# A change to a kernel

A Trainium2 kernel in raw Bass. Each change is traced through the code before it is run; then its result is given, and at the end why.

## The kernel

This version passes the check below.

~~~python
from contextlib import ExitStack
import concourse.bass as bass
from concourse import mybir
from concourse.alu_op_type import AluOpType as ALU
FP32 = mybir.dt.float32
BF16 = mybir.dt.bfloat16
FP16 = mybir.dt.float16
INT32 = mybir.dt.int32
ACT = mybir.ActivationFunctionType
AX = mybir.AxisListType
P = 128
BIG = 1.0e30
LN_EPS = 1e-5
COS_EPS = 1e-4
ROUND_H = 1.5 * 2.0 ** 12
SCALE_L = 2.0 ** 12
SCALE_V = 2.0 ** 8
V_LIMIT = 2.0 ** 6
EXPONENT = 0x7F800000
FP16_MAX = 65504.0
SCALE_QK = 2.0 ** 6
class Chain:
    def __init__(self, engine, semaphore, base=0):
        self.engine, self.semaphore, self.base, self.count = engine, semaphore, base, 0
    def step(self, instruction):
        instruction.then_inc(self.semaphore, 1)
        self.count += 1
        self.engine.wait_ge(self.semaphore, self.base + self.count)
def build_program(nc, a, out):
    x_d, adj_d = a["x"], a["adj"]
    N = x_d.shape[0]
    NT = N // P
    CH = 512
    NCH = N // CH
    TPC = CH // P
    HID = a["L0_ffn_W1"].shape[1]
    KB = HID // P
    NE = a["L0_ffn_Wg"].shape[1]
    HALF = 64
    NGATE = 3
    NRING = 4
    with ExitStack() as ctx:
        def sb(name, shape, dtype=FP32):
            return ctx.enter_context(nc.sbuf_tensor(name, shape, dtype))
        def sem(name):
            return ctx.enter_context(nc.semaphore(name))
        X = sb("X", [P, NT, P])
        FV = sb("FV", [P, NT, P + 2])
        F = FV[:, :, 0:P]
        FT = sb("FT", [P, N + HALF])
        MASK = sb("MASK", [P, NT, N], BF16)
        MASKT = sb("MASKT", [P, NT, N], BF16)
        identity = sb("identity", [P, P])
        identity_b = sb("identity_b", [P, P], BF16)
        ones = sb("ones", [P, P])
        rank = sb("rank", [P, NE])
        WT = sb("WT", [P, 2, P])
        W1 = sb("W1", [P, HID])
        b1 = sb("b1", [P, KB])
        Wg = sb("Wg", [P, KB, NE])
        bg = sb("bg", [P, NE])
        Wfc = sb("Wfc", [P, P])
        w_att = sb("w_att", [P, 2])
        b_att = sb("b_att", [P, 2])
        bfc = sb("bfc", [P, P])
        watt = sb("watt", [P, 2, P])
        batt = sb("batt", [P, 1])
        stats = sb("stats", [P, NT, 6])
        meanvar = sb("meanvar", [P, NT, 2])
        var = sb("var", [P, NT])
        std = sb("std", [P, NT])
        rstd = sb("rstd", [P, NT])
        newton = sb("newton", [P, NT])
        empty = sb("empty", [P, TPC])
        den = sb("den", [P, TPC])
        rden = sb("rden", [P, TPC])
        wrow = sb("wrow", [P, TPC])
        s_src = sb("s_src", [P, NT])
        s_dst = sb("s_dst", [P, NT])
        s_max = sb("s_max", [P, NT])
        s_shift = sb("s_shift", [P, NT])
        lg = sb("lg", [P, NE]); nmx = sb("nmx", [P, 1]); ex = sb("ex", [P, NE]); se = sb("se", [P, 1])
        rs = sb("rs", [P, 1]); pr = sb("pr", [P, NE]); pm = sb("pm", [P, 1]); cand = sb("cand", [P, NE])
        cm = sb("cm", [P, 1]); wsel = sb("wsel", [P, NE])
        WORK = 10752
        work = sb("work", [P, WORK])
        def region(at, words, pattern=None, **sizes):
            view = work[:, at:at + words]
            return view.rearrange(pattern, **sizes) if pattern else view
        QKT = [region(w * N, N).bitcast(FP16).rearrange("p (w n) -> p w n", w=2) for w in range(2)]
        adj_rows = [work[:, 2 * N + s * N:3 * N + s * N].bitcast(INT32) for s in range(2)]
        QK = region(4 * N, 2 * CH, "p (t w d) -> p t w d", t=TPC, w=2)
        Wraw = region(4 * N + 2 * CH, 2 * P, "p (w d) -> p w d", w=2)
        RING = 3 * N + CH
        arg = [FT[:, CH * k:CH * (k + 1)] for k in range(NRING)]
        E = [region(RING + CH * k, CH) for k in range(NRING)]
        HT = [region(0, KB * CH, "p (k n) -> p k n", k=KB),
              FV[:].rearrange("p t d -> p (t d)")[:, 0:KB * CH].rearrange("p (k n) -> p k n", k=KB)]
        Wd = region(N, KB * NE * P, "p (k e c) -> p k e c", k=KB, e=NE)
        YB = region(3 * N, NE * P, "p (e c) -> p e c", e=NE)
        YW = region(3 * N + NE * P, NE * P, "p (e c) -> p e c", e=NE)
        bd = region(3 * N + 2 * NE * P, NE * P, "p (e c) -> p e c", e=NE)
        H2V = region(0, NT * (P + 2), "p (t d) -> p t d", t=NT)
        H2 = H2V[:, :, 0:P]
        s_row = region(NT * (P + 2), N)
        scratch = region(2 * N + HALF, N // 2).bitcast(BF16)
        diag = region(3 * N, CH, "p (t d) -> p t d", t=TPC)
        HH = region(0, N)
        SMALL = N
        c_, hc, sig_i = (region(SMALL + 2 * k, 2) for k in range(3))
        h_low = region(SMALL + 6, 1).bitcast(FP16)
        rounding = region(SMALL + 8, 3)
        h_sums = region(SMALL + 14, 3)
        h_steps = region(SMALL + 18, 4).bitcast(FP16).rearrange("p (q s) -> p q s", q=2)
        Z = region(SMALL + 24, 16, "p (q s) -> p q s", q=2)
        v_max = region(SMALL + 46, 1)
        v_pow = region(SMALL + 47, 1)
        v_inv = region(SMALL + 48, 1)
        result = region(3 * N, N, "p (c t d) -> p c t d", c=NCH, t=TPC)
        mask_words = MASK[:, 0:3, :].rearrange("p t n -> p (t n)").bitcast(FP32)
        U = mask_words[:, 0:NGATE * P].rearrange("p (g d) -> p g d", g=NGATE)
        V = mask_words[:, NGATE * P:2 * NGATE * P].rearrange("p (g d) -> p g d", g=NGATE)
        bias_rows = mask_words[:, 2 * NGATE * P:3 * NGATE * P].rearrange("p (g d) -> p g d", g=NGATE)
        gate_bias = mask_words[0:1, 2 * NGATE * P:3 * NGATE * P].rearrange("p (g d) -> p g d", g=NGATE)
        Vres = mask_words[:, 3 * NGATE * P:4 * NGATE * P].rearrange("p (g d) -> p g d", g=NGATE)
        Vparts = mask_words[:, 4 * NGATE * P:5 * NGATE * P].bitcast(FP16).rearrange("p (g s d) -> p g s d", g=NGATE, s=2)
        VH_AT = 5 * NGATE * P
        Vlow = mask_words[:, VH_AT:VH_AT + NGATE * P // 2].bitcast(FP16).rearrange("p (g d) -> p g d", g=NGATE)
        psum = ctx.enter_context(nc.psum_tensor("psum", [P, 8, CH], FP32))
        def bank(k):
            return psum[:, k, :]
        def heads(c):
            return psum[:, 4 + 2 * (c % 2):6 + 2 * (c % 2), 0:2 * (P + 1)].rearrange("p b (s d) -> p b s d", d=P + 1)
        def bank_rows(k):
            return psum[:, k, :].rearrange("p (t d) -> p t d", d=P)
        x_loaded, wqk_loaded = sem("x_loaded"), sem("wqk_loaded")
        adj_loaded = [sem("adj_loaded_even"), sem("adj_loaded_odd")]
        ffn_loaded, gat_loaded, wd_loaded, rec_loaded = sem("ffn_loaded"), sem("gat_loaded"), sem("wd_loaded"), sem("rec_loaded")
        zeroed, constants = sem("zeroed"), sem("constants")
        dve_chain, norm_chain = sem("dve_chain"), sem("norm_chain")
        g0_stats = sem("g0_stats")
        norm_ready, norm_root = sem("norm_ready"), sem("norm_root")
        var_ready, std_ready = sem("var_ready"), sem("std_ready")
        f_ready = sem("f_ready")
        wt_transposed, wt_copied = sem("wt_transposed"), sem("wt_copied")
        ft_transposed, ft_copied = sem("ft_transposed"), sem("ft_copied")
        qk_ready, qk_squared, qk_scaled = sem("qk_ready"), sem("qk_squared"), sem("qk_scaled")
        qk_transposed, upper_ready, lower_ready = sem("qk_transposed"), sem("upper_ready"), sem("lower_ready")
        mask_rows, mask_transposed = sem("mask_rows"), sem("mask_transposed")
        mask_copied = sem("mask_copied")
        g = []
        for layer in range(2):
            g.append({name: sem(f"g{layer}_{name}") for name in (
                "s_ready", "arg_ready", "e_ready", "e_used", "rows_added", "chain", "diag_ready", "shift_row_ready")})
        ht_ready, ht_gelu = sem("ht_ready"), sem("ht_gelu")
        y_ready, y_taken, lg_ready, ex_ready = sem("y_ready"), sem("y_taken"), sem("lg_ready"), sem("ex_ready")
        x_chain, x_stats = sem("x_chain"), sem("x_stats")
        h2_ready, h2_taken = sem("h2_ready"), sem("h2_taken")
        w_chain, w_ready, scol_ready = sem("w_chain"), sem("w_ready"), sem("scol_ready")
        srow_ready, srow_copied, mask_free = sem("srow_ready"), sem("srow_copied"), sem("mask_free")
        bias_zeroed, rec_start = sem("bias_zeroed"), sem("rec_start")
        i_summed, g_summed, o_summed = sem("i_summed"), sem("g_summed"), sem("o_summed")
        i_ready, g_ready, o_ready, tanh_ready = sem("i_ready"), sem("g_ready"), sem("o_ready"), sem("tanh_ready")
        o_negated, h_ready, low_ready = sem("o_negated"), sem("h_ready"), sem("low_ready")
        state_ready, hc_ready = sem("state_ready"), sem("hc_ready")
        out_transposed, result_ready, stored = sem("out_transposed"), sem("result_ready"), sem("stored")
        block = ctx.enter_context(nc.Block())
        @block.sync
        def _(sp):
            sp.dma_start(X[:], x_d.rearrange("(t p) d -> p t d", p=P)).then_inc(x_loaded, 16)
            for pair, base in (("Wq", 0), ("Wk", 1)):
                sp.dma_start(Wraw[:, base, :], a[f"L0_gnn_{pair}"]).then_inc(wqk_loaded, 16)
            adj_pairs = adj_d.rearrange("(b s p) n -> b s p n", s=2, p=P)
            with sp.Fori(0, NT // 2) as b:
                for s in range(2):
                    sp.wait_ge(mask_rows, 2 * b + s + 1)
                    sp.dma_start(adj_rows[s], adj_pairs[bass.ds(b, 1), s, :, :].rearrange("b p n -> p (b n)")).then_inc(adj_loaded[s], 16)
            sp.wait_ge(g[0]["rows_added"], NCH + 1)
            for k in range(KB):
                sp.dma_start(Wd[:, k, :, :], a["L0_ffn_Wd"][:, k * P:(k + 1) * P, :].rearrange("e p c -> p e c")).then_inc(wd_loaded, 16)
            sp.dma_start(bd, a["L0_ffn_bd"].rearrange("(o e) c -> o e c", o=1).to_broadcast([P, NE, P])).then_inc(wd_loaded, 16)
            sp.wait_ge(bias_zeroed, 1)
            for k, name in enumerate(("i", "c", "o")):
                sp.dma_start(U[:, k, :], a[f"L1_ffn_U_{name}"]).then_inc(rec_loaded, 16)
                sp.dma_start(V[:, k, :], a[f"L1_ffn_V_{name}"]).then_inc(rec_loaded, 16)
                sp.dma_start(gate_bias[:, k, :], a[f"L1_ffn_b_{name}"].rearrange("(o d) -> o d", o=1)).then_inc(rec_loaded, 16)
            out_chunks = out.rearrange("(c t p) d -> c p t d", p=P, t=TPC)
            for c in range(NCH):
                sp.wait_ge(result_ready, c + 1)
                sp.dma_start(out_chunks[c], result[:, c, :, :]).then_inc(stored, 16)
            sp.wait_ge(stored, 16 * NCH)
        @block.gpsimd
        def _(pool):
            pool.memset(identity[:], 1.0).then_inc(zeroed, 1)
            pool.memset(identity_b[:], 1.0).then_inc(zeroed, 1)
            pool.memset(ones[:], 1.0).then_inc(constants, 1)
            for e in range(NE):
                pool.memset(rank[:, e:e + 1], float(NE - e)).then_inc(constants, 1)
            pool.memset(FV[:, :, P:P + 1], 1.0).then_inc(constants, 1)
            pool.wait_ge(zeroed, 2)
            for m in (identity, identity_b):
                pool.affine_select(out=m[:], in_=m[:], compare_op=ALU.is_equal, fill=0.0, base=0,
                                   pattern=[[-1, P]], channel_multiplier=1).then_inc(constants, 1)
        @block.tensor
        def _(pe):
            pe.wait_ge(constants, NE + 4)
            pe.wait_ge(wqk_loaded, 32)
            for w in range(2):
                last = nc.tensor.transpose(bank_rows(0)[:, w, :], Wraw[:, w, :], identity[:])
            last.then_inc(wt_transposed, 1)
            pe.wait_ge(wt_copied, 1)
            def transpose_rows(n, chunks, b0=0):
                for c in chunks:
                    pe.wait_ge(f_ready, n * NCH + c + 1)
                    if c >= 2:
                        pe.wait_ge(ft_copied, n * NCH + c - 1)
                    for t in range(TPC):
                        last = nc.tensor.transpose(bank_rows(b0 + c % 2)[:, t, :], F[:, TPC * c + t, :], identity[:])
                    last.then_inc(ft_transposed, 1)
            transpose_rows(0, range(NCH))
            pe.wait_ge(ft_copied, NCH)
            def transpose_mask(it):
                b0 = 4 * (it % 2)
                pe.wait_ge(mask_rows, it + 3)
                pe.wait_ge(mask_copied, it + 1)
                into = psum[:, b0:b0 + 2, :].rearrange("p b n -> p (b n)").bitcast(BF16)
                for j in range(NT):
                    last = nc.tensor.transpose(
                        into[:, j * P:(j + 1) * P],
                        MASK[:, it, j * P:(j + 1) * P], identity_b[:])
                last.then_inc(mask_transposed, 1)
            for c in range(NCH):
                pe.wait_ge(qk_scaled, c + 1)
                for t in range(TPC):
                    last = nc.tensor.matmul(psum[:, 2 + t // 2, (t % 2) * 2 * P:(t % 2 + 1) * 2 * P],
                                            FT[:, (TPC * c + t) * P:(TPC * c + t + 1) * P],
                                            WT[:].rearrange("p w d -> p (w d)"), start=True, stop=True)
                last.then_inc(qk_ready, 1)
                for it in range(max(c * TPC - 2, 0), c * TPC + 2):
                    transpose_mask(it)
                pe.wait_ge(qk_scaled, c + 2)
                pe.wait_ge(upper_ready, c + 1)
                pe.wait_ge(lower_ready, c + 1)
                for w in range(2):
                    for t in range(TPC):
                        last = nc.tensor.transpose(bank_rows(6 + w)[:, t, :], QK[:, t, w, :], identity[:])
                last.then_inc(qk_transposed, 1)
            transpose_mask(NT - 2)
            transpose_mask(NT - 1)
            pe.wait_ge(upper_ready, NCH + 1)
            pe.wait_ge(lower_ready, NCH + 1)
            pe.wait_ge(mask_copied, NT + 2)
            def attend(s, c, values, ahead):
                for j in range(NT):
                    ahead(j)
                    pe.wait_ge(s["e_ready"], c * NT + j + 1)
                    if j == 0 and c >= 2:
                        pe.wait_ge(s["rows_added"], c)
                    for t in range(TPC):
                        last = nc.tensor.matmul(heads(c)[:, t // 2, t % 2, :], E[j % NRING][:, t * P:(t + 1) * P],
                                                values[:, j, 0:P + 1], start=j == 0 and t % 2 == 0, stop=j == NT - 1,
                                                skip_group_check=True)
                    last.then_inc(s["e_used"], 1)
            s = g[0]
            def score(c, j):
                pe.wait_ge(s["arg_ready"], c * NT + j + 1)
                for q_part, k_part in ((0, 1), (1, 0), (0, 0)):
                    last = nc.tensor.matmul(bank(j % NRING), QKT[q_part][:, 0, j * P:(j + 1) * P],
                                            QKT[k_part][:, 1, bass.ds(c * CH, CH)],
                                            start=q_part < k_part, stop=q_part == k_part)
                last.then_inc(s["s_ready"], 1)
            def scores_ahead(c, last_chunk=False):
                def ahead(j):
                    if j + 2 < NT:
                        score(c, j + 2)
                    elif not last_chunk:
                        score(c + 1, j + 2 - NT)
                return ahead
            score(0, 0)
            score(0, 1)
            for c in range(NCH):
                attend(s, c, FV, scores_ahead(c, last_chunk=c == NCH - 1))
            def hidden(c):
                for k in range(KB):
                    pe.wait_ge(ht_gelu, c * KB + k + 1)
                    nc.tensor.matmul(bank(6 + k % 2), W1[:, k * P:(k + 1) * P], FT[:, c * CH:(c + 1) * CH],
                                     start=True, stop=True).then_inc(ht_ready, 1)
            transpose_rows(1, range(NCH))
            pe.wait_ge(ffn_loaded, 64)
            pe.wait_ge(ft_copied, 2 * NCH)
            hidden(0)
            pe.wait_ge(wd_loaded, 16 * (KB + 1))
            for c in range(NCH):
                for t in range(TPC):
                    pe.wait_ge(y_taken, c * TPC + t + 1)
                    b0 = 3 * (t % 2)
                    for k in range(KB):
                        if t == 0:
                            pe.wait_ge(ht_gelu, c * KB + k + 3)
                        lhsT = HT[c % 2][:, k, t * P:(t + 1) * P]
                        nc.tensor.matmul(bank(b0 + 2)[:, 0:NE], lhsT, Wg[:, k, :], start=k == 0, stop=k == KB - 1)
                        for half in range(2):
                            last = nc.tensor.matmul(
                                bank(b0 + half), lhsT,
                                Wd[:, k, half * NE // 2:(half + 1) * NE // 2, :].rearrange("p e c -> p (e c)"),
                                start=k == 0, stop=k == KB - 1)
                    last.then_inc(y_ready, 1)
                    if t == 1 and c + 1 < NCH:
                        hidden(c + 1)
            pe.wait_ge(y_taken, NT + 2)
            transpose_rows(2, range(2))
            pe.wait_ge(w_ready, 1)
            for c in range(NCH):
                pe.wait_ge(ft_copied, 2 * NCH + c + 1)
                if c >= 2:
                    pe.wait_ge(srow_copied, c - 1)
                nc.tensor.matmul(bank(4 + c % 2), watt[:, 1, :], FT[:, c * CH:(c + 1) * CH],
                                 start=True, stop=True).then_inc(srow_ready, 1)
                if c < 2:
                    transpose_rows(2, (c + 2,))
            for c in range(NCH):
                if c >= 2:
                    pe.wait_ge(h2_taken, c - 1)
                for t in range(TPC):
                    i = TPC * c + t
                    last = nc.tensor.matmul(bank_rows(2 + c % 2)[:, t, :], FT[:, i * P:(i + 1) * P], Wfc[:],
                                            start=True, stop=True)
                last.then_inc(h2_ready, 1)
                for t in range(TPC):
                    i = TPC * c + t
                    last = nc.tensor.matmul(bank(6)[:, 2 * i:2 * i + 2], FT[:, i * P:(i + 1) * P], w_att[:],
                                            start=True, stop=True)
            last.then_inc(scol_ready, 1)
            pe.wait_ge(h2_taken, NCH)
            s = g[1]
            def shift_row(c):
                pe.wait_ge(s["diag_ready"], c + 1)
                nc.tensor.matmul(psum[:, bass.ds(c, 1), :].rearrange("p o n -> p (o n)"), ones[:],
                                 diag.rearrange("p t d -> p (t d)"), start=True, stop=True).then_inc(s["shift_row_ready"], 1)
            def shift_ahead(c):
                def ahead(j):
                    if j == NT - 2 and c + 1 < NCH:
                        shift_row(c + 1)
                return ahead
            shift_row(0)
            for c in range(NCH):
                attend(s, c, H2V, shift_ahead(c))
            def keep_busy(b, times):
                for part in range(times):
                    nc.tensor.matmul(bank(b)[:, HALF:CH], identity_b[:], MASKT[:, part % NGATE, 0:CH - HALF],
                                     start=False, stop=False, skip_group_check=True)
            keep_busy(1, 28)
            transpose_rows(3, range(2), b0=6)
            def gate_biases(k, gate):
                nc.tensor.matmul(bank(NGATE * k + gate)[:, 0:HALF], bias_rows[:, gate, :], ones[:, 0:HALF],
                                 start=True, stop=False, skip_group_check=True)
            def gate_inputs(k, gate, at):
                nc.tensor.matmul(bank(NGATE * k + gate)[:, 0:HALF], U[:, gate, :], FT[:, at:at + HALF],
                                 start=False, stop=False, skip_group_check=True)
            pe.wait_ge(rec_start, 1)
            pe.wait_ge(ft_copied, 3 * NCH + 1)
            for gate in range(NGATE):
                gate_biases(0, gate)
                gate_inputs(0, gate, 0)
            transpose_rows(3, range(2, NCH), b0=6)
            pe.wait_ge(ft_copied, 4 * NCH)
            for t in range(N):
                    k, col, q = t // HALF % 2, t % HALF, t % 2
                    def gate_sum(gate, summed):
                        into = bank(NGATE * k + gate)[:, col:col + 1]
                        for part in range(1, -1, -1):
                            nc.tensor.matmul(into, Vparts[:, gate, part, :], h_steps[:, q, 2:3],
                                             start=False, stop=False, skip_group_check=True)
                        if gate == 0:
                            pe.wait_ge(low_ready, t + 1)
                        nc.tensor.matmul(into, Vlow[:, gate, :], h_low[:, q:q + 1],
                                         start=False, stop=True, skip_group_check=True).then_inc(summed, 1)
                    pe.wait_ge(h_ready, t + 1)
                    gate_sum(0, i_summed)
                    gate_sum(1, g_summed)
                    gate_sum(2, o_summed)
                    keep_busy(NGATE * (1 - k) + 2, NGATE - col % 2 if 56 <= col < 62 else NGATE)
                    if t - col + HALF < N and col in (56, 58, 60):
                        gate_biases(1 - k, (col - 56) // 2)
                    if t - col + HALF < N and col in (57, 59, 61):
                        gate_inputs(1 - k, (col - 56) // 2, t - col + HALF)
            pe.wait_ge(state_ready, 2 * N)
            for c in range(NCH):
                if c >= 2:
                    pe.wait_ge(result_ready, c - 1)
                for t in range(TPC):
                    at = (TPC * c + t) * P
                    last = nc.tensor.transpose(bank_rows(c % 2)[:, t, :], HH[:, at:at + P], identity[:])
                last.then_inc(out_transposed, 1)
        @block.scalar
        def _(act):
            act.dma_start(W1[:], a["L0_ffn_W1"]).then_inc(ffn_loaded, 16)
            act.dma_start(b1[:], a["L0_ffn_b1"].rearrange("(k p) -> p k", p=P),
                          allow_slow_non_contiguous=True).then_inc(ffn_loaded, 16)
            act.dma_start(Wg[:], a["L0_ffn_Wg"].rearrange("(k p) e -> p k e", p=P)).then_inc(ffn_loaded, 16)
            act.dma_start(bg[:], a["L0_ffn_bg"].rearrange("(o e) -> o e", o=1).to_broadcast([P, NE])).then_inc(ffn_loaded, 16)
            act.dma_start(Wfc[:], a["L1_gnn_W_fc"]).then_inc(gat_loaded, 16)
            act.dma_start(bfc[:], a["L1_gnn_b_fc"].rearrange("(o d) -> o d", o=1).to_broadcast([P, P])).then_inc(gat_loaded, 16)
            for w in range(2):
                act.dma_start(watt[:, w, :], a["L1_gnn_w_att"].rearrange("(w o d) -> w o d", w=2, o=1)[w].to_broadcast([P, P])).then_inc(gat_loaded, 16)
            act.dma_start(batt[:], a["L1_gnn_b_att"].rearrange("(o d) -> o d", o=1).to_broadcast([P, 1])).then_inc(gat_loaded, 16)
            roots = [0]
            def root(n):
                roots[0] += 1
                act.wait_ge(var_ready, roots[0])
                nc.scalar.activation(std[:, 0:n], var[:, 0:n], ACT.Sqrt).then_inc(std_ready, 1)
            def copy_ft(n, b0=0):
                for c in range(NCH):
                    act.wait_ge(ft_transposed, n * NCH + c + 1)
                    nc.scalar.copy(FT[:, c * CH:(c + 1) * CH], bank(b0 + c % 2)).then_inc(ft_copied, 1)
            act.wait_ge(wt_transposed, 1)
            nc.scalar.copy(WT[:].rearrange("p w d -> p (w d)"), bank(0)[:, 0:2 * P]).then_inc(wt_copied, 1)
            root(NT)
            copy_ft(0)
            act.sem_inc(mask_copied, 2)
            act.sem_inc(upper_ready, 1)
            def copy_mask(c, m):
                it, b0 = c * TPC + m, 4 * (m % 2)
                act.wait_ge(mask_transposed, it + 1)
                nc.scalar.copy(MASKT[:, :, bass.ds(it * P, P)],
                               psum[:, b0:b0 + 2, :].rearrange("p b n -> p (b n)").bitcast(BF16)
                               .rearrange("p (j i) -> p j i", i=P)).then_inc(mask_copied, 1)
            def norms(c, first):
                act.wait_ge(qk_ready, c + 1)
                act.wait_ge(qk_transposed, c + 1)
                nc.scalar.activation(QK.rearrange("p t w d -> p (t w d)"), psum[:, 2:4, :].rearrange("p b n -> p (b n)"),
                                     ACT.Square).then_inc(qk_squared, 1)
                if not first:
                    copy_mask(c, -2)
                    copy_mask(c, -1)
                act.wait_ge(norm_ready, c + 1)
                nc.scalar.activation(std[:, 0:2 * TPC], var[:, 0:2 * TPC], ACT.Sqrt).then_inc(norm_root, 1)
                copy_mask(c, 0)
                copy_mask(c, 1)
                act.wait_ge(qk_transposed, c + 2)
                nc.scalar.copy(QKT[0][:, :, bass.ds(c * CH, CH)], psum[:, 6:8, :]).then_inc(upper_ready, 1)
            norms(0, True)
            with act.Fori(1, NCH) as c:
                norms(c, False)
            copy_mask(NCH, -2)
            copy_mask(NCH, -1)
            def exps(s, scale):
                for c in range(NCH):
                    for j in range(NT):
                        act.wait_ge(s["arg_ready"], c * NT + j + 1 + NRING)
                        if c * NT + j >= NRING:
                            act.wait_ge(s["e_used"], c * NT + j + 1 - NRING)
                        nc.scalar.activation(E[j % NRING], arg[j % NRING], ACT.Exp, scale=scale).then_inc(s["e_ready"], 1)
            nc.scalar.preload_act_table(ACT.Exp)
            exps(g[0], 1.0 / SCALE_QK ** 2)
            root(NT)
            nc.scalar.preload_act_table(ACT.Gelu)
            act.sem_inc(ht_gelu, 2)
            copy_ft(1)
            act.wait_ge(ffn_loaded, 64)
            def gelus(c):
                nc.scalar.preload_act_table(ACT.Gelu)
                if c >= 2:
                    act.wait_ge(y_ready, (c - 1) * TPC)
                for k in range(KB):
                    act.wait_ge(ht_ready, c * KB + k + 1)
                    nc.scalar.activation(HT[c % 2][:, k, :], bank(6 + k % 2), ACT.Gelu, bias=b1[:, k:k + 1]).then_inc(ht_gelu, 1)
                nc.scalar.preload_act_table(ACT.Exp)
            gelus(0)
            for c in range(NCH):
                for t in range(TPC):
                    if t == 1 and c + 1 < NCH:
                        gelus(c + 1)
                    act.wait_ge(lg_ready, c * TPC + t + 1)
                    nc.scalar.activation(ex[:], lg[:], ACT.Exp, bias=nmx[:], accum_out=se[:]).then_inc(ex_ready, 1)
            root(NT)
            nc.scalar.preload_act_table(ACT.Exp)
            for c in range(NCH):
                act.wait_ge(ft_transposed, 2 * NCH + c + 1)
                nc.scalar.copy(FT[:, c * CH:(c + 1) * CH], bank(c % 2)).then_inc(ft_copied, 1)
                act.wait_ge(srow_ready, c + 1)
                nc.scalar.activation(s_row[:, c * CH:(c + 1) * CH], bank(4 + c % 2), ACT.Identity,
                                     bias=b_att[:, 1:2]).then_inc(srow_copied, 1)
            exps(g[1], 1.0)
            root(NT)
            nc.scalar.preload_act_table(ACT.Sigmoid)
            copy_ft(3, b0=6)
            for t in range(N):
                    k, col, q = t // HALF % 2, t % HALF, slice(t % 2, t % 2 + 1)
                    act.wait_ge(i_summed, t + 1)
                    nc.scalar.activation(sig_i[:, q], bank(NGATE * k)[:, col:col + 1], ACT.Sigmoid, scale=1.0 / SCALE_V).then_inc(i_ready, 1)
                    act.wait_ge(g_summed, t + 1)
                    nc.scalar.activation(bank(6 + t % 2)[:, 0:1], bank(NGATE * k + 1)[:, col:col + 1], ACT.Tanh, scale=1.0 / SCALE_V).then_inc(g_ready, 1)
                    act.wait_ge(o_summed, t + 1)
                    nc.scalar.activation(Z[:, t % 2, 3:8:4], bank(NGATE * k + 2)[:, col:col + 1].to_broadcast([P, 2]),
                                         ACT.Sigmoid, scale=1.0 / SCALE_V).then_inc(o_ready, 1)
                    act.wait_ge(g_ready, t + 1)
                    act.wait_ge(hc_ready, t + 1)
                    nc.scalar.activation(Z[:, t % 2, 0:3:2], bank(6 + t % 2)[:, 0:1].to_broadcast([P, 2]), ACT.Tanh,
                                         bias=hc[:, q], scale=sig_i[:, q]).then_inc(tanh_ready, 1)
        @block.vector
        def _(dve):
            v = nc.vector
            chain = Chain(dve, dve_chain)
            roots = [0]
            def inverse_root(link, n, gain=1.0):
                link.step(v.reciprocal(rstd[:, 0:n], std[:, 0:n]))
                link.step(v.tensor_tensor(newton[:, 0:n], rstd[:, 0:n], rstd[:, 0:n], ALU.mult))
                link.step(v.tensor_tensor(newton[:, 0:n], newton[:, 0:n], var[:, 0:n], ALU.mult))
                link.step(v.tensor_scalar(newton[:, 0:n], newton[:, 0:n], -0.5 * gain, 1.5 * gain, ALU.mult, ALU.add))
                link.step(v.tensor_tensor(rstd[:, 0:n], rstd[:, 0:n], newton[:, 0:n], ALU.mult))
            def statistics(rows):
                for t in rows:
                    last = v.bn_stats(stats[:, t, :], X[:, t, :])
                    if t == rows[-1]:
                        chain.step(last)
            def layernorm(rows):
                statistics(rows)
                for t in range(NT):
                    last = v.bn_aggr(meanvar[:, t, :], stats[:, t, :])
                chain.step(last)
                v.tensor_scalar(var[:], meanvar[:, :, 1], LN_EPS, None, ALU.add).then_inc(var_ready, 1)
                roots[0] += 1
                dve.wait_ge(std_ready, roots[0])
                inverse_root(chain, NT)
                for t in range(NT):
                    last = v.tensor_scalar(F[:, t, :], X[:, t, :], meanvar[:, t, 0:1], rstd[:, t:t + 1],
                                           ALU.subtract, ALU.mult)
                    if t % TPC == TPC - 1:
                        last.then_inc(f_ready, 1)
            def make_mask(c, m):
                dve.wait_ge(adj_loaded[m % 2], 16 * (2 * c + m // 2 + 1))
                v.tensor_scalar(MASK[:, bass.ds(c * TPC + m, 1), :].rearrange("p o n -> p (o n)"), adj_rows[m % 2],
                                0.0, -BIG, ALU.is_le, ALU.mult).then_inc(mask_rows, 1)
            dve.sem_inc(mask_rows, 2)
            dve.wait_ge(x_loaded, 16)
            layernorm(range(NT))
            make_mask(0, 0)
            make_mask(0, 1)
            dve.sem_inc(lower_ready, 1)
            dve.sem_inc(qk_scaled, 1)
            dve.sem_inc(qk_transposed, 1)
            def normalise(c, ahead):
                link = Chain(dve, norm_chain, c * 6)
                dve.wait_ge(qk_squared, c + 1)
                n = 2 * TPC
                link.step(v.tensor_reduce(var[:, 0:n], QK.rearrange("p t w d -> p (t w) d"), AX.X, ALU.add))
                v.tensor_scalar(var[:, 0:n], var[:, 0:n], COS_EPS * COS_EPS, None, ALU.max).then_inc(norm_ready, 1)
                make_mask(c, 2)
                dve.wait_ge(norm_root, c + 1)
                inverse_root(link, n, SCALE_QK)
                v.tensor_tensor(QK.rearrange("p t w d -> p (t w) d"),
                                psum[:, 2:4, :].rearrange("p b (w d) -> p (b w) d", d=P),
                                rstd[:, 0:n].unsqueeze(2).to_broadcast([P, n, P]), ALU.mult).then_inc(qk_scaled, 1)
                make_mask(c, 3)
                dve.wait_ge(upper_ready, c + 2)
                v.tensor_tensor(QKT[1][:, :, bass.ds(c * CH, CH)], psum[:, 6:8, :],
                                QKT[0][:, :, bass.ds(c * CH, CH)], ALU.subtract).then_inc(lower_ready, 1)
                if ahead == 4:
                    make_mask(c, 4)
                    make_mask(c, 5)
            with dve.Fori(0, NCH - 1) as c:
                normalise(c, 4)
            normalise(NCH - 1, 2)
            def attend(s, c, first, mask_score, weigh_sums, add_rows, steps, ahead=lambda c, j: None):
                for j in range(NT):
                    if j >= NRING or not first:
                        dve.wait_ge(s["e_ready"], c * NT + j + 1 - NRING)
                    mask_score(c, j)
                    if not first:
                        if j == 8:
                            weigh_sums(s, c - 1, steps)
                        if j == 9:
                            add_rows(s, c - 1)
                    ahead(c, j)
            def sums_of(c):
                return heads(c)[:, :, :, P]
            def pairs(tile):
                return tile[:].rearrange("p (b s) -> p b s", s=2)
            def tile_of(rows, t):
                return rows[:, bass.ds(t, 1), :].rearrange("p o d -> p (o d)")
            def x_row(c, t):
                return tile_of(X, c * TPC + t)
            def add_output(s, c):
                for t in range(TPC):
                    last = v.scalar_tensor_tensor(x_row(c, t), heads(c)[:, t // 2, t % 2, 0:P], rden[:, t:t + 1],
                                                  x_row(c, t), ALU.mult, ALU.add)
                last.then_inc(s["rows_added"], 1)
            def open_graph(s):
                dve.sem_inc(s["arg_ready"], NRING)
                dve.sem_inc(s["rows_added"], 1)
            def close_graph(s, weigh_sums, steps):
                weigh_sums(s, NCH - 1, steps)
                add_output(s, NCH - 1)
                dve.wait_ge(s["rows_added"], NCH + 1)
            s = g[0]
            open_graph(s)
            def mask_score_0(c, j):
                dve.wait_ge(s["s_ready"], c * NT + j + 1)
                v.scalar_tensor_tensor(arg[j % NRING], bank(j % NRING), -SCALE_QK ** 2,
                                       MASKT[:, j:j + 1, bass.ds(c * CH, CH)].rearrange("p o n -> p (o n)"),
                                       ALU.add, ALU.min).then_inc(s["arg_ready"], 1)
            def weigh_sums_0(s, c, steps):
                link = Chain(dve, s["chain"], c * steps)
                dve.wait_ge(s["e_used"], (c + 1) * NT)
                link.step(v.tensor_scalar(pairs(empty), sums_of(c), 0.0, None, ALU.is_equal))
                link.step(v.tensor_tensor(pairs(den), sums_of(c), pairs(empty), ALU.add))
                link.step(v.reciprocal(rden[:], den[:]))
                link.step(v.tensor_scalar(wrow[:], empty[:], 0.5, 0.5, ALU.mult, ALU.add))
                link.step(v.tensor_scalar(rden[:], rden[:], 0.5, None, ALU.mult))
                for t in range(TPC):
                    last = v.scalar_tensor_tensor(x_row(c, t), F[:, c * TPC + t, :],
                                                  wrow[:, t:t + 1], x_row(c, t), ALU.mult, ALU.add)
                link.step(last)
                assert link.count == steps
            def statistics_0(c, j):
                if c >= 1 and j == 10:
                    link = Chain(dve, g0_stats, c - 1)
                    dve.wait_ge(s["rows_added"], c + 1)
                    for t in range(TPC):
                        last = v.bn_stats(tile_of(stats, c * TPC + t - TPC), tile_of(X, c * TPC + t - TPC))
                    link.step(last)
            for c in range(NCH):
                attend(s, c, c == 0, mask_score_0, weigh_sums_0, add_output, 6, statistics_0)
            close_graph(s, weigh_sums_0, 6)
            layernorm(range(NT - TPC, NT))
            dve.sem_inc(y_taken, 2)
            dve.wait_ge(gat_loaded, 80)
            link = Chain(dve, w_chain)
            for w in range(2):
                link.step(v.tensor_tensor_reduce(YB[:, 0, :], Wfc[:], watt[:, w, :], 1.0, 0.0, ALU.mult, ALU.add,
                                                 w_att[:, w:w + 1]))
                link.step(v.tensor_tensor_reduce(YB[:, 0, :], bfc[:], watt[:, w, :], 1.0, 0.0, ALU.mult, ALU.add,
                                                 b_att[:, w:w + 1]))
            v.tensor_copy(watt[:, 1, :], w_att[:, 1:2].to_broadcast([P, P])).then_inc(w_ready, 1)
            dve.wait_ge(ffn_loaded, 64)
            dve.wait_ge(wd_loaded, 16 * (KB + 1))
            with dve.Fori(0, NCH) as c:
                for t in range(TPC):
                    b0 = 3 * (t % 2)
                    link = Chain(dve, x_chain, (c * TPC + t) * 10)
                    dve.wait_ge(y_ready, c * TPC + t + 1)
                    link.step(v.tensor_tensor(lg[:], bank(b0 + 2)[:, 0:NE], bg[:], ALU.add))
                    v.tensor_reduce(nmx[:], lg[:], AX.X, ALU.max, negate=True).then_inc(lg_ready, 1)
                    link.step(v.tensor_tensor(YB, psum[:, b0:b0 + 2, :].rearrange("p b (e c) -> p (b e) c", c=P), bd, ALU.add))
                    dve.wait_ge(ex_ready, c * TPC + t + 1)
                    link.step(v.reciprocal(rs[:], se[:]))
                    link.step(v.tensor_scalar(pr[:], ex[:], rs[:], None, ALU.mult))
                    link.step(v.tensor_reduce(pm[:], pr[:], AX.X, ALU.max))
                    link.step(v.scalar_tensor_tensor(cand[:], pr[:], pm[:], rank[:], ALU.is_equal, ALU.mult))
                    link.step(v.tensor_reduce(cm[:], cand[:], AX.X, ALU.max))
                    link.step(v.scalar_tensor_tensor(wsel[:], cand[:], cm[:], pr[:], ALU.is_equal, ALU.mult))
                    link.step(v.tensor_tensor(YW, YB, wsel[:].unsqueeze(2).to_broadcast([P, NE, P]), ALU.mult))
                    link.step(v.tensor_reduce(YB[:, 0, :], YW.rearrange("p e c -> p c e"), AX.X, ALU.add))
                    row = X[:, bass.ds(c * TPC + t, 1), :].rearrange("p o d -> p (o d)")
                    v.tensor_tensor(row, row, YB[:, 0, :], ALU.add).then_inc(y_taken, 1)
                    dve.wait_ge(y_taken, c * TPC + t + 3)
                    v.bn_stats(tile_of(stats, c * TPC + t), row).then_inc(x_stats, 1)
            dve.wait_ge(y_taken, NT + 2)
            dve.wait_ge(x_stats, NT)
            layernorm(())
            for c in range(NCH):
                dve.wait_ge(h2_ready, c + 1)
                if c == 0:
                    v.memset(H2V[:, :, P:P + 1], 1.0)
                v.tensor_tensor(H2[:, c * TPC:(c + 1) * TPC, :], bank_rows(2 + c % 2),
                                bfc[:].unsqueeze(1).to_broadcast([P, TPC, P]), ALU.add).then_inc(h2_taken, 1)
            dve.wait_ge(scol_ready, 1)
            s_cols = bank(6)[:, 0:2 * NT].rearrange("p (t w) -> p w t", w=2)
            chain.step(v.tensor_scalar(s_dst[:], s_cols[:, 1, :], b_att[:, 1:2], None, ALU.add))
            chain.step(v.tensor_scalar(s_src[:], s_cols[:, 0, :], b_att[:, 0:1], batt[:], ALU.add, ALU.add))
            dve.wait_ge(srow_copied, NCH)
            def largest(t):
                if t >= 1:
                    dve.wait_ge(mask_free, t)
                v.tensor_tensor_reduce(scratch, s_row, MASK[:, t, :], 1.0, -3.0e38, ALU.add, ALU.max,
                                       s_max[:, t:t + 1]).then_inc(mask_free, 1)
            def shifts(c):
                here = slice(c * TPC, (c + 1) * TPC)
                dve.wait_ge(mask_free, (c + 1) * TPC)
                chain.step(v.tensor_tensor(s_max[:, here], s_max[:, here], s_src[:, here], ALU.add))
                chain.step(v.tensor_tensor(s_shift[:, here], s_src[:, here], s_max[:, here], ALU.subtract))
                if c >= 1:
                    dve.wait_ge(s["shift_row_ready"], c)
                v.tensor_tensor(diag, identity[:].unsqueeze(1).to_broadcast([P, TPC, P]),
                                s_shift[:, here].unsqueeze(2).to_broadcast([P, TPC, P]),
                                ALU.mult).then_inc(s["diag_ready"], 1)
            def shifts_ahead(c, j):
                if c + 1 < NCH and j in (2, 5, 9, 11):
                    largest((c + 1) * TPC + (2, 5, 9, 11).index(j))
                if c + 1 < NCH and j == 12:
                    shifts(c + 1)
                if c + 2 == NCH and j == 13:
                    dve.wait_ge(mask_free, NT)
                    v.memset(bias_rows, 0.0).then_inc(bias_zeroed, 1)
                if c >= 1 and j == 13:
                    dve.wait_ge(s["rows_added"], c + 1)
                    statistics(range((c - 1) * TPC, c * TPC))
            s = g[1]
            open_graph(s)
            for t in range(TPC):
                largest(t)
            shifts(0)
            def mask_score_1(c, j):
                if j == 0:
                    dve.wait_ge(s["shift_row_ready"], c + 1)
                v.scalar_tensor_tensor(arg[j % NRING], bank(c), s_dst[:, j:j + 1], MASKT[:, j, c * CH:(c + 1) * CH],
                                       ALU.add, ALU.add).then_inc(s["arg_ready"], 1)
            def weigh_sums_1(s, c, steps):
                link = Chain(dve, s["chain"], c * steps)
                dve.wait_ge(s["e_used"], (c + 1) * NT)
                link.step(v.reciprocal(pairs(rden), sums_of(c)))
            for c in range(NCH):
                attend(s, c, c == 0, mask_score_1, weigh_sums_1, add_output, 1, shifts_ahead)
            dve.wait_ge(rec_loaded, 16 * 3 * NGATE)
            chain.step(v.tensor_reduce(v_max, V.rearrange("p g d -> p (g d)"), AX.X, ALU.max, apply_absolute_value=True))
            chain.step(v.tensor_scalar(v_max, v_max, 1.0 / V_LIMIT, 1.0, ALU.mult, ALU.max))
            chain.step(v.tensor_scalar(v_pow.bitcast(INT32), v_max.bitcast(INT32), EXPONENT, None, ALU.bitwise_and))
            chain.step(v.reciprocal(v_inv, v_pow))
            chain.step(v.tensor_scalar(Vres, V, v_inv, SCALE_V, ALU.mult, ALU.mult))
            chain.step(v.tensor_copy(Vparts[:, :, 0, :], Vres))
            chain.step(v.tensor_tensor(Vres, Vres, Vparts[:, :, 0, :], ALU.subtract))
            chain.step(v.tensor_copy(Vparts[:, :, 1, :], Vres))
            chain.step(v.tensor_scalar(Vres, V, SCALE_V / SCALE_L, FP16_MAX, ALU.mult, ALU.min))
            chain.step(v.tensor_scalar(Vlow, Vres, -FP16_MAX, None, ALU.max))
            chain.step(v.tensor_scalar(gate_bias, gate_bias, SCALE_V, None, ALU.mult))
            v.tensor_scalar(U, U, SCALE_V, None, ALU.mult).then_inc(rec_start, 1)
            close_graph(s, weigh_sums_1, 1)
            layernorm(range(NT - TPC, NT))
            for part, value in ((Z[:, :, 1:2], ROUND_H), (Z[:, :, 6:7], 1.0),
                                (rounding, 0.0)):
                chain.step(v.memset(part, value))
            chain.step(v.memset(rounding[:, 1:2], ROUND_H))
            chain.step(v.tensor_scalar(rounding[:, 2:3], v_pow, -ROUND_H, None, ALU.mult))
            chain.step(v.tensor_copy(Z[:, :, 4:5], v_pow.unsqueeze(1).to_broadcast([P, 2, 1])))
            v.memset(hc[:, 0:1], 0.0).then_inc(hc_ready, 1)
            v.memset(h_steps[:, 0, 2:3], 0.0).then_inc(h_ready, 1)
            v.memset(h_low[:, 0:1], 0.0).then_inc(low_ready, 1)
            for t in range(N):
                z, q, r = Z[:, t % 2, :], slice(t % 2, t % 2 + 1), slice(1 - t % 2, 2 - t % 2)
                h = HH[:, t:t + 1]
                dve.wait_ge(o_ready, t + 1)
                v.tensor_scalar(z[:, 5:6], z[:, 3:4], -1.0, None, ALU.mult).then_inc(o_negated, 1)
                dve.wait_ge(tanh_ready, t + 1)
                v.tensor_tensor_scan(h_steps[:, 1 - t % 2, 0:3], z[:, 2:5], rounding, 1.0,
                                     ALU.mult, ALU.add).then_inc(h_ready, 1)
                dve.wait_ge(o_negated, t + 1)
                with nc.allow_low_precision(reason="summed in float32; the remainder goes to TensorE in fp16, as h's rounded part does"):
                    v.tensor_tensor_reduce(h_sums, z[:, 0:3], z[:, 5:8], SCALE_L, -ROUND_H * SCALE_L,
                                           ALU.mult, ALU.add, h_low[:, r]).then_inc(low_ready, 1)
                v.tensor_tensor(h, z[:, 2:3], z[:, 3:4], ALU.mult).then_inc(state_ready, 1)
                dve.wait_ge(hc_ready, t + 1)
                v.scalar_tensor_tensor(c_[:, q], bank(6 + t % 2)[:, 0:1], sig_i[:, q], hc[:, q],
                                       ALU.mult, ALU.add).then_inc(state_ready, 1)
                dve.wait_ge(state_ready, 2 * t + 2)
                v.tensor_tensor(hc[:, r], h, c_[:, q], ALU.mult).then_inc(hc_ready, 1)
            for c in range(NCH):
                dve.wait_ge(out_transposed, c + 1)
                v.tensor_tensor(result[:, c, :, :], bank_rows(c % 2), X[:, c * TPC:(c + 1) * TPC, :], ALU.add).then_inc(result_ready, 1)
_INS = ['x', 'adj', 'L0_gnn_Wq', 'L0_gnn_Wk', 'L0_ffn_W1', 'L0_ffn_b1', 'L0_ffn_Wg', 'L0_ffn_bg', 'L0_ffn_Wd',
        'L0_ffn_bd', 'L1_gnn_W_fc', 'L1_gnn_b_fc', 'L1_gnn_w_att', 'L1_gnn_b_att',
        'L1_ffn_U_i', 'L1_ffn_V_i', 'L1_ffn_b_i', 'L1_ffn_U_c', 'L1_ffn_V_c', 'L1_ffn_b_c',
        'L1_ffn_U_o', 'L1_ffn_V_o', 'L1_ffn_b_o']
def kernel(**inputs):
    import numpy as _np
    import concourse.bacc as _bacc
    from concourse import mybir as _mybir
    from concourse.bass_utils import run_bass_kernel_spmd as _run
    nc = _bacc.Bacc("TRN2", target_bir_lowering=False, num_devices=1)
    arrays, args = {}, {}
    for name in _INS:
        a = _np.ascontiguousarray(inputs[name])
        if a.ndim == 0:
            a = a.reshape(1)
        arrays[f"in_{name}_dram"] = a
        args[name] = nc.dram_tensor(f"in_{name}_dram", a.shape, _mybir.dt.from_np(a.dtype), kind="ExternalInput").ap()
    out = nc.dram_tensor("out_0_dram", inputs['x'].shape, _mybir.dt.float32, kind="ExternalOutput").ap()
    build_program(nc, args, out)
    r = _run(nc, [arrays], core_ids=[0])
    return r.results[0]["out_0_dram"]
~~~

## The check

Each version is built for the chip and then run in the instruction-level simulator with its race detector on. The run must end, and the outputs must be finite and agree with the reference within bounds. A version can fail by a data race, a semaphore race, a deadlock, NaN or inf, wrong values, a read of memory that it has not written, or a refusal by the build. The simulator fills memory that was never written with NaN and refuses most reads of bytes that still belong to an earlier tile. The race detector takes semaphore waits and drains, with what follows from them, as order. Queue order serves between TensorE's matmuls and transposes, except in the row-tile case below; on another engine it does not order a compute instruction's write after an earlier compute instruction's read, whatever the distance. It also counts as data races, when nothing orders them, two engines on one PSUM bank and 32-partition quadrant, reads included; two matmuls from different row tiles of one tiling mode into one bank and quadrant; and two Pool instructions in which different Q7 cores both read or both write the same 16 partitions, the cores being counted from each operand's start partition. A wait on an engine's compute instruction covers its earlier compute instructions. Most reads of SBUF or PSUM bytes last written under another tensor's name are refused, padding included.

## Change 1, to the kernel above

~~~diff
--- before.py
+++ after.py
@@ -39,6 +39,8 @@
     HALF = 64
     NGATE = 3
     NRING = 4
+    POOLED = 2
+    ONDVE = N // P * (NRING - 1) // NRING
     with ExitStack() as ctx:
         def sb(name, shape, dtype=FP32):
             return ctx.enter_context(nc.sbuf_tensor(name, shape, dtype))
@@ -159,6 +161,7 @@
         w_chain, w_ready, scol_ready = sem("w_chain"), sem("w_ready"), sem("scol_ready")
         srow_ready, srow_copied, mask_free = sem("srow_ready"), sem("srow_copied"), sem("mask_free")
         bias_zeroed, rec_start = sem("bias_zeroed"), sem("rec_start")
+        moved_ready, pool_ready = sem("moved_ready"), sem("pool_ready")
         i_summed, g_summed, o_summed = sem("i_summed"), sem("g_summed"), sem("o_summed")
         i_ready, g_ready, o_ready, tanh_ready = sem("i_ready"), sem("g_ready"), sem("o_ready"), sem("tanh_ready")
         o_negated, h_ready, low_ready = sem("o_negated"), sem("h_ready"), sem("low_ready")
@@ -201,6 +204,12 @@
             for m in (identity, identity_b):
                 pool.affine_select(out=m[:], in_=m[:], compare_op=ALU.is_equal, fill=0.0, base=0,
                                    pattern=[[-1, P]], channel_multiplier=1).then_inc(constants, 1)
+            for c in range(NCH):
+                for j in range(POOLED, NT, NRING):
+                    done = (c * NT + j) // NRING
+                    pool.wait_ge(moved_ready, done + 1)
+                    pool.tensor_tensor(arg[POOLED], arg[POOLED], MASKT[:, j, c * CH:(c + 1) * CH],
+                                       ALU.add).then_inc(pool_ready, 1)
         @block.tensor
         def _(pe):
             pe.wait_ge(constants, NE + 4)
@@ -481,7 +490,23 @@
                 act.wait_ge(srow_ready, c + 1)
                 nc.scalar.activation(s_row[:, c * CH:(c + 1) * CH], bank(4 + c % 2), ACT.Identity,
                                      bias=b_att[:, 1:2]).then_inc(srow_copied, 1)
-            exps(g[1], 1.0)
+            s = g[1]
+            def moved(c, j):
+                if c * NT + j >= NRING:
+                    act.wait_ge(s["e_ready"], c * NT + j + 1 - NRING)
+                act.wait_ge(s["shift_row_ready"], c + 1)
+                nc.scalar.activation(arg[POOLED], bank(c), ACT.Identity, bias=s_dst[:, j:j + 1]).then_inc(moved_ready, 1)
+            for c in range(NCH):
+                for j in range(NT):
+                    if j % NRING == 0:
+                        moved(c, j + POOLED)
+                    if j % NRING == POOLED:
+                        act.wait_ge(pool_ready, (c * NT + j) // NRING + 1)
+                    else:
+                        act.wait_ge(s["arg_ready"], NRING + c * ONDVE + j - (j + NRING - 1 - POOLED) // NRING + 1)
+                    if c * NT + j >= NRING:
+                        act.wait_ge(s["e_used"], c * NT + j + 1 - NRING)
+                    nc.scalar.activation(E[j % NRING], arg[j % NRING], ACT.Exp).then_inc(s["e_ready"], 1)
             root(NT)
             nc.scalar.preload_act_table(ACT.Sigmoid)
             copy_ft(3, b0=6)
@@ -562,11 +587,12 @@
             with dve.Fori(0, NCH - 1) as c:
                 normalise(c, 4)
             normalise(NCH - 1, 2)
-            def attend(s, c, first, mask_score, weigh_sums, add_rows, steps, ahead=lambda c, j: None):
+            def attend(s, c, first, mask_score, weigh_sums, add_rows, steps, ahead=lambda c, j: None, elsewhere=None):
                 for j in range(NT):
-                    if j >= NRING or not first:
-                        dve.wait_ge(s["e_ready"], c * NT + j + 1 - NRING)
-                    mask_score(c, j)
+                    if j % NRING != elsewhere:
+                        if j >= NRING or not first:
+                            dve.wait_ge(s["e_ready"], c * NT + j + 1 - NRING)
+                        mask_score(c, j)
                     if not first:
                         if j == 8:
                             weigh_sums(s, c - 1, steps)
@@ -711,7 +737,7 @@
                 dve.wait_ge(s["e_used"], (c + 1) * NT)
                 link.step(v.reciprocal(pairs(rden), sums_of(c)))
             for c in range(NCH):
-                attend(s, c, c == 0, mask_score_1, weigh_sums_1, add_output, 1, shifts_ahead)
+                attend(s, c, c == 0, mask_score_1, weigh_sums_1, add_output, 1, shifts_ahead, POOLED)
             dve.wait_ge(rec_loaded, 16 * 3 * NGATE)
             chain.step(v.tensor_reduce(v_max, V.rearrange("p g d -> p (g d)"), AX.X, ALU.max, apply_absolute_value=True))
             chain.step(v.tensor_scalar(v_max, v_max, 1.0 / V_LIMIT, 1.0, ALU.mult, ALU.max))
~~~

### Trace

1. The diff, hunk by hunk.
- Constants: `POOLED = 2` and `ONDVE = N // P * (NRING - 1) // NRING`.
- Semaphores: `moved_ready` and `pool_ready` are added.
- Pool: a loop adds `MASKT[:, j, chunk c]` to `arg[2]` in place, waits on `moved_ready` and increments `pool_ready`.
- ScalarE: `exps(g[1], 1.0)` is replaced. `moved` reads PSUM `bank(c)` and `s_dst`, and writes `arg[2]`. The Exp loop waits on `pool_ready` or a recounted `arg_ready`.
- DVE `attend`: the `e_ready` wait and `mask_score` are skipped where `j % NRING == elsewhere`.
- The layer 1 call passes `POOLED`. Layer 0 keeps `None` and is unchanged.

2. Sizes. N is not printed. `transpose_mask` packs NT blocks of 128 bf16 columns into two banks, which hold 4096 bytes, or 2048 columns. `transpose_rows(2, range(2))` and `transpose_rows(2, (c + 2,))` for c < 2 cover chunks 0..3. Both give NCH = 4, N = 2048 and NT = 16, so ONDVE = 16·3//4 = 12.

3. Does the `arg_ready` count match? `open_graph` adds 4, and DVE adds one per unpooled j. The ScalarE wait is 4 + 12c + j − (j+1)//4 + 1.
- c=0: j=0 gives 5, j=1 gives 6, j=3 gives 7, j=4 gives 8, j=7 gives 4+7−2+1 = 10. The DVE sequence j = 0, 1, 3, 4, 5, 7 yields the values 5..10.
- c=3, j=15: 4+36+15−4+1 = 52, and the final value is 4+48 = 52.
The counts agree. In layer 1 TensorE never waits on `arg_ready`; only `score` does, on g[0].

4. Do the new semaphores count correctly? `moved(c, j + POOLED)` runs at j = 0, 4, 8, 12, four times a chunk. Pool uses `done = (c*16 + j)//4` for j = 2, 6, 10, 14, which is 0..3 at c=0 and 15 at c=3, j=14. It waits for `done + 1`, the matching `moved`. The Exp at j=2 waits `pool_ready >= 1`, and the one at (3,14) waits for 16. Each semaphore has a single incrementing engine.

5. Reuse of `arg[2]`, which is FT columns 1024..1535.
- `moved(0,6)` waits `e_ready >= 3`, the Exp of j=2 that read `arg[2]`. That Exp had waited on `pool_ready >= 1`, so Pool's first write is also covered.
- `moved(1,2)` waits `e_ready >= 15`, the Exp of (0,14).
- `moved(0,2)` overwrites FT after TensorE's last reads. It waits `shift_row_ready >= 1`, and `shift_row(0)` follows those matmuls on TensorE, so the wait covers them. ScalarE's own `copy` into chunk 2 is covered through TensorE's `ft_copied` wait.
- Consecutive Pool instructions are separated by `pool_ready`, Exp, `e_ready` and `moved_ready`, and all operands start at partition 0.
- `copy_ft(3)` later waits on `ft_transposed`, which follows TensorE's wait on the last `e_ready`.
Every access to this slot is ordered by a wait.

6. New reads and operands. `s_dst` is written by `chain.step(v.tensor_scalar(s_dst[:], ...))` before `shifts(0)` increments `diag_ready`. `shift_row(0)` waits on that, and `moved` waits on `shift_row_ready`. `MASKT` was written by ScalarE's `copy_mask`, and Pool's wait on a later ScalarE instruction covers it. The Pool operands `arg[2]` and `MASKT` are both SBUF, so the ban on PSUM for GpSimd is not touched. The mix of fp32 and bf16 inputs on Pool is a case on which the Trainium skill does not say. The value is bank + `s_dst` + mask, the same sum as `mask_score_1` forms.

7. Can the waits form a cycle at a chunk boundary? `moved(1,2)` needs `shift_row_ready >= 2`. TensorE issues `shift_row(1)` at c=0, j=14, before its wait on `e_ready >= 15`, and needs `diag_ready >= 2`. DVE gives that in `shifts(1)` at j=12, after `mask_score(0,12)`, which waits `e_ready >= 9`. ScalarE reaches Exp 9 without anything from chunk 1. It issues `moved(1,2)` only after Exp (0,15), which needs `e_used >= 12` and `arg_ready >= 16`, both reachable. No cycle forms there.

8. PSUM `bank(c)` now has two readers. Formerly only `mask_score_1` read it, on DVE: `v.scalar_tensor_tensor(arg[j % NRING], bank(c), ...)`. Now ScalarE also runs `nc.scalar.activation(arg[POOLED], bank(c), ACT.Identity, ...)`. Both read all 128 partitions and 512 columns, so they share every quadrant. Is there an order between them at c=0?
- `moved(0,2)`: c·16 + j = 2 < 4, so it has no `e_ready` wait. Its only wait is `shift_row_ready >= 1`.
- `mask_score_1(0,0)`: `first` holds and j < 4, so it has no `e_ready` wait. Its only wait is `shift_row_ready >= 1`.
- Does ScalarE wait on DVE's read first? The wait `arg_ready >= 5` stands after `moved` in the loop. Earlier ScalarE waits (`srow_ready`, `ft_transposed`, `var_ready`) refer to instructions that precede `shift_row(0)`.
- Does DVE wait on ScalarE's read first? It never waits on `moved_ready` or `pool_ready`. Its first `e_ready` wait comes at j=4, so the reads at j = 0, 1, 3 go without it.
One increment by the `shift_row(0)` matmul releases both engines onto bank 0.

9. Does a read against a read count? The Trainium skill, "PSUM — Partial Sum Buffer", states that two engines on one bank and quadrant at once raise a collision error, ScalarE read with VectorE read included, and that colliding readers mostly get wrong data. The check counts two engines on one bank and quadrant as a data race, reads included. The pair in step 8 meets that definition whichever engine arrives first.

10. Later trips.
- Middle: `moved(1,6)` waits `e_ready >= 19` and is issued after Exp (1,3), whose wait `arg_ready >= 19` covers DVE's reads up to (1,3). DVE's (1,4) waits `e_ready >= 17` and (1,5) waits 18, both Exps issued before `moved(1,6)`. These reads of bank 1 are unordered with it.
- Last: `moved(3,14)` follows Exp (3,11), and DVE's (3,12) waits only `e_ready >= 57`. The same gap appears on bank 3.

11. The waits removed from DVE are the `e_ready` waits at j = 2, 6, 10, 14. They guarded DVE's write to `arg[2]`, which has moved away. `weigh_sums`, `add_rows` and `shifts_ahead` act at other values of j and keep their own waits. Space does not grow apart from two semaphores.

12. Weighing. The counts, the reuse of `arg[2]` and the chunk boundary all close. A build refusal of the mixed-dtype Pool add would come earlier, but no printed line shows one. The unordered ScalarE and VectorE reads of bank 0, in `moved(0,2)` and `mask_score_1(0,0)`, exist on every schedule and recur in every chunk. The forecast is that the race detector stops the run there with a PSUM bank conflict.

Verdict before the run: it fails with a data race (chance of passing: 3 in 100).

### Result

The version failed with a data race.

~~~text
PsumBankConflict: PSUM bank conflict (core 0): Activation READ(psum) and the earlier DVE READ(psum) both use PSUM bank 0, partitions 0-31, and nothing orders them: the earlier instruction is DVE instruction #554 and engine Activation is only synchronized with DVE instructions through #549.
Prior Instruction I-50613 : DVE TensorScalarPtr out=[dt.float32@FT_set+1536:[[2112, 128], [1, 512]]] in=[dt.float32@psum_set:[[4096, 128], [1, 512]], dt.float32@s_dst_set+3:[[16, 128], [1, 1]], dt.bfloat16@MASKT_set+6144:[[32768, 128], [1, 512]]] op0=AluOpType.add reverse0=False op1=AluOpType.add reverse1=False apply_transpose=False is_tensor_scalar_addr=False is_scalar_tensor_tensor=True is_tensor_tensor_scan=False negate_second_output=False  update:S[g1_arg_ready]++1
Current Instruction I-31039 : ACT Activation wait:S[g1_shift_row_ready]>=1 out=[dt.float32@FT_set+1024:[[2112, 128], [1, 512]]] in=[dt.float32@psum_set:[[4096, 128], [1, 512]], dt.float32@s_dst_set+2:[[16, 128], [1, 1]], 1, 0] func=ActivationFunctionType.Identity  update:S[moved_ready]++1
~~~

## Trying a fix

Step 8 found it: the message pairs `moved(0,2)` (`s_dst` +2) with VectorE's read at j=3 (`s_dst` +3), bank 0; step 10 covers later groups. VectorE must wait for each group's `moved`; in reverse, the previous group's last Exp already waits `arg_ready`.

~~~diff
--- before.py
+++ after.py
@@ -729,4 +729,6 @@
             shifts(0)
             def mask_score_1(c, j):
+                if j % NRING == 0:
+                    dve.wait_ge(moved_ready, (c * NT + j) // NRING + 1)
                 if j == 0:
                     dve.wait_ge(s["shift_row_ready"], c + 1)
~~~

VectorE's three reads in a group now follow that group's `moved`, and the next `moved` follows the Exp at j%4 == 3, which waits for the last of them. The sixteen counts close. A cycle is the new risk, but each `moved` needs only the previous group and a shift row whose `diag_ready` comes earlier, at j=12. A second fault in the Pool add remains possible, though the wiring of its slot looks ordered. Chance of passing: 90 in 100.

The patched version passed the check.

The run confirms that with `moved_ready` awaited at each group's first j, no bank conflict remains in the simulator; it was not run on a chip. The patch cures the fault. VectorE gives up running its reads ahead into the next group. Not tried: `moved` could instead wait for the group's first read, and VectorE for that `moved` at j % 4 == 1. "comes earlier, at j=12" fails for chunk 0: `shifts(0)` precedes the loop.

## Why change 1 failed

In the passing kernel `mask_score_1` was the only reader of `bank(c)` in this phase, ordered behind the matmul by `shift_row_ready`. That wait orders each reader after the write, not the two readers with each other. The rule is the Trainium skill's, "PSUM — Partial Sum Buffer": by that page a chip raises `PSUM_COLLISION` when the reads overlap, and the readers mostly get wrong data (not run on a chip).

The trace in hindsight. The forecast was right. Steps 8 and 9 decided it. Step 12 named `mask_score_1(0,0)`; the message names j = 3, which step 8 lists among the unordered reads.

Step 11 is false in "act at other values of j": `shifts_ahead` calls `largest` at j = 2, a pooled index, for c = 0, 1, 2. It keeps its `mask_free` wait, so the outcome stands.

Step 2 inferred N; the strides 2112 and 32768 confirm N = 2048, NT = 16. The doubt of step 6 is settled for the build and the simulator: the patched version keeps the mixed-dtype Pool add and passed. The later conflicts of step 10 were not reached in the failing run; the patched version's wait recurs in every group and orders those reads too.

To carry over. When part of a loop's PSUM reads moves to another engine, list every engine that reads or writes that bank and quadrant and look for an order by waits between each two of them, the readers included.
